# A change to a kernel

A Trainium2 kernel in raw Bass for eight cores. Each change is traced through the code before it is run; then its result is given, and at the end why.

## The inputs

From the reference program:

~~~python
kernel_name = 'mk_prb_d1_jaxref_2048_74f4a0'
def setup_inputs(seed: int = 0):
    np.random.seed(seed)
    _w = jnp.asarray
    def _L0_attn_setup():
        import jax, jax.numpy as jnp
        import numpy as np
        EPS = 1.1920929e-07
        def _rms(x):
            return x * jax.lax.rsqrt(jnp.mean(x * x, axis=-1, keepdims=True) + EPS)
        key = jax.random.key(seed)
        k0, k1, k2, k3 = jax.random.split(key, 4)
        B, S, D, DFF = (4, 2048, 2048, 8192)
        x = jax.random.normal(k0, (B, S, D), dtype=jnp.float32)
        w_qkv = jax.random.normal(k1, (3 * D, D), dtype=jnp.float32) * 0.02
        w_swiglu = jax.random.normal(k2, (2 * DFF, D), dtype=jnp.float32) * 0.02
        w_out = jax.random.normal(k3, (D, DFF), dtype=jnp.float32) * 0.02
        return {'x': x, 'w_qkv': w_qkv, 'w_swiglu': w_swiglu, 'w_out': w_out}
    _L0_attn_in = _L0_attn_setup()
    def _L0_ffn_setup():
        import jax, jax.numpy as jnp
        import numpy as np
        HIDDEN = 2048
        INTER = 8192
        SCALE = 64.0
        def fwht(x):
            orig_shape = x.shape
            n = orig_shape[-1]
            x = x.reshape(-1, n)
            h = 1
            while h < n:
                x = x.reshape(-1, n // (2 * h), 2, h)
                a, b = (x[:, :, 0, :], x[:, :, 1, :])
                x = jnp.stack([a + b, a - b], axis=2).reshape(-1, n)
                h *= 2
            return (x / jnp.sqrt(jnp.asarray(n, x.dtype))).reshape(orig_shape)
        key = jax.random.key(seed)
        ks = jax.random.split(key, 8)
        inp = jax.random.normal(ks[0], (4, 2048, HIDDEN), dtype=jnp.float32)
        SU_ug = jnp.where(jax.random.bernoulli(ks[1], 0.5, (HIDDEN,)), 1.0, -1.0).astype(jnp.float32)
        SU_dp = jnp.where(jax.random.bernoulli(ks[2], 0.5, (INTER,)), 1.0, -1.0).astype(jnp.float32)
        Wscale_ug = jax.random.uniform(ks[3], (2 * INTER,), jnp.float32, 0.5, 1.5)
        Wscale_dp = jax.random.uniform(ks[4], (HIDDEN,), jnp.float32, 0.5, 1.5)
        W_up = jax.random.normal(ks[5], (INTER, HIDDEN), dtype=jnp.float32) * 0.02
        W_gate = jax.random.normal(ks[6], (INTER, HIDDEN), dtype=jnp.float32) * 0.02
        W_down = jax.random.normal(ks[7], (HIDDEN, INTER), dtype=jnp.float32) * 0.02
        return {'input': inp, 'SU_ug': SU_ug, 'SU_dp': SU_dp, 'Wscale_ug': Wscale_ug, 'Wscale_dp': Wscale_dp, 'W_up': W_up, 'W_gate': W_gate, 'W_down': W_down}
    _L0_ffn_in = _L0_ffn_setup()
    _d = {
        "L0_attn_x": _L0_attn_in["x"],
        "L0_attn_w_qkv": _L0_attn_in["w_qkv"],
        "L0_attn_w_swiglu": _L0_attn_in["w_swiglu"],
        "L0_attn_w_out": _L0_attn_in["w_out"],
        "L0_ffn_SU_ug": _L0_ffn_in["SU_ug"],
        "L0_ffn_SU_dp": _L0_ffn_in["SU_dp"],
        "L0_ffn_Wscale_ug": _L0_ffn_in["Wscale_ug"],
        "L0_ffn_Wscale_dp": _L0_ffn_in["Wscale_dp"],
        "L0_ffn_W_up": _L0_ffn_in["W_up"],
        "L0_ffn_W_gate": _L0_ffn_in["W_gate"],
        "L0_ffn_W_down": _L0_ffn_in["W_down"],
    }
    _x0 = _d["L0_attn_x"]
    _d["L0_attn_x"] = jax.random.normal(jax.random.fold_in(jax.random.key(seed), 1), (2, 8192, 2048), dtype=_x0.dtype)
    del _x0
    return _d
~~~

## The kernel

This version passes the check below. Parts that the changes do not touch are left out, as marked.

~~~python
import numpy as np
import ml_dtypes
import concourse.bass as bass
import concourse.mybir as mybir
from contextlib import ExitStack
from concourse.bass_utils import run_bass_kernel_spmd
F32 = mybir.dt.float32
BF16 = mybir.dt.bfloat16
AF = mybir.ActivationFunctionType
ALU = mybir.AluOpType
D = 2048
T = 2048
NT = 4
TTK = 512
KCH = 16
NB = 48
NO = 16
# ... lines 18 to 27 left out
class Prog:
    def __init__(self, nc, es):
# ... lines 30 to 42 left out
        self.wdT = ap("wdT", [128, 128, 1024], F32, kind=inp)
# ... lines 44 to 52 left out
        self.xq_sp = ap("xq_sp", [NT, 128, KCH, TTK], BF16, kind=mid)
# ... lines 54 to 56 left out
        self.res_sp = ap("res_sp", [16, 128, T], F32, kind=mid)
        self.proj_sp = ap("proj_sp", [16, 128, T], F32, kind=mid)
        self.wdm_sp = ap("wdm_sp", [16, 128, 64 * 128], F32, kind=mid)
# ... lines 60 to 64 left out
        self.cmsk = sb("cmsk", [128, 4], F32)
# ... lines 66 to 73 left out
        self.bank = [es.enter_context(nc.psum_tensor(f"bank{i}", [128, TTK], F32)) for i in range(8)]
    def place(self, name, off, shape, dt):
        return self.nc.alloc_sbuf_tensor_at(name, shape, dt, offset=self.base + int(off))
    def at(self, name, kb, shape, dt):
        return self.place(name, (128 + kb) * KB, shape, dt)
    def sem(self, name):
        return self.es.enter_context(self.nc.semaphore(name))
    def sems(self, name, n):
        return [self.sem(f"{name}{i}") for i in range(n)]
    def w0(self, kc, c0, n):
        a = c0 // 512 * 8192 + kc * 512 + c0 % 512
        return self.big[:, a:a + n]
# ... lines 86 to 91 stand in the diff
        s = g.sem
        self.c_in = g.sems("f_c_in", 8)
        self.on_dv = s("f_on_dv")
        self.c_dv = s("f_c_dv")
        self.w_in = g.sems("f_w_in", 8)
        self.fm_in, self.tm_in = g.sems("f_fm_in", 5), g.sems("f_tm_in", 2)
# ... lines 98 to 103 stand in the diff
        self.os_dv, self.os_ac, self.ov_dv = s("o_os_dv"), s("o_os_ac"), s("o_ov_dv")
        self.odg_dv, self.ob_pe, self.ob_ac, self.os_st = s("o_dg_dv"), s("o_b_pe"), s("o_b_ac"), s("o_s_st")
        self.oxq_dv, self.oxq_st = s("o_xq_dv"), s("o_xq_st")
        self.rx_in, self.rx_dv, self.rx_st = g.sems("o_rx_in", 2), s("o_rx_dv"), g.sems("o_rx_st", 2)
        at = g.at
        self.xt = [at(f"f_xt{i}", 4 * i, [128, D], BF16) for i in range(2)]
        self.bco = at("f_bco", 8, [128, 512], F32)
        self.ot = [at(f"f_ot{i}", 10 + 2 * i, [128, TTK], F32) for i in range(2)]
        self.odg = at("f_odg", 10, [128, 640], F32)
        self.eye = at("f_eye", 14, [128, 128], F32)
        self.dg = at("f_dg", 14.5, [128, 128], F32)
        self.ones = at("f_ones", 15, [128, 128], F32)
        self.s0 = at("f_s0", 15.5, [128, 128], F32)
        self.acc_w = at("f_acc_w", 16, [128, D], F32)
        self.acc_kv = at("f_acc_kv", 24, [128, D], F32)
        self.xc = [at(f"f_xc{i}", 32 + 4 * i, [128, D], BF16) for i in range(5)]
        self.w = [at(f"f_w{i}", 52 + 4 * i, [128, D], BF16) for i in range(3)]
# ... lines 121 to 129 stand in the diff
        self.td = at("f_td", 74.5, [128, 16], F32)
# ... lines 131 to 152 stand in the diff
                q.wait_ge(self.st_dv, 4 * (b - 1))
            q.dma_start(out=self.xt[b % 2][:, :], in_=g.xf_tm[b]).then_inc(self.tm_in[b % 2], 16)
        def weight(i):
            half, c = divmod(i, 4)
            q.dma_start(out=g.big[:, 8192 * i:8192 * i + 8192], in_=g.wqkvT[1 + half, c]
                        ).then_inc(self.w_in[i], 16)
        tm(0)
        fm(0)
# ... lines 161 to 185 stand in the diff
    def sync(self, s):
        g = self.g
        def rx_load(o, i):
            n = 4 * o + i
            if n >= 2:
                s.wait_ge(self.rx_st[n % 2], 16 * (n // 2))
            s.dma_start(out=self.rx[n % 2][:, :], in_=g.xo_fm[o][:, 512 * i:512 * i + 512]
                        ).then_inc(self.rx_in[n % 2], 16)
        s.dma_start(out=self.eye[:, :], in_=g.eye[:, :]).then_inc(self.c_in[7], 16)
        s.dma_start(out=g.h128sb[:, :], in_=g.h128in[:, :]).then_inc(self.c_in[0], 16)
        s.dma_start(out=g.cmsk[:, :], in_=g.cmask[:, :]).then_inc(self.c_in[1], 16)
        s.dma_start(out=self.sudp[:, :], in_=g.su_dp2[:, :]).then_inc(self.c_in[2], 16)
        s.dma_start(out=g.suug[:, :], in_=g.su_ug2[:, :]).then_inc(self.c_in[3], 16)
# ... lines 199 to 275 stand in the diff
            s.wait_ge(self.st_dv, 4 * b + 3)
            s.activation(self.sm(b, 4), self.sm(b, 2), AF.Ln).then_inc(self.sm_ac, 1)
            s.wait_ge(self.sm_ac, 2 * b + 1)
            s.activation(self.sm(b, 5), self.sm(b, 4), AF.Exp, scale=-0.5).then_inc(self.sm_ac, 1)
        def own_scale(o):
            a = 5 * o
            s.wait_ge(self.os_dv, 4 * (o + 1))
            s.activation(self.os[:, 4:5], self.os[:, 2:3], AF.Ln).then_inc(self.os_ac, 1)
            s.activation(self.os[:, 5:6], self.os[:, 3:4], AF.Ln).then_inc(self.os_ac, 1)
            s.wait_ge(self.os_ac, a + 2)
# ... lines 286 to 310 stand in the diff
            s.activation(self.sm(b, 11), self.sm(b, 10), AF.Ln, scale=1.0 / D,
                         bias=self.sm(b, 3)).then_inc(self.sg_ac, 1)
# ... lines 313 to 327 stand in the diff
                    s.wait_ge(self.rx_dv, 8 * o)
                s.copy(self.bco[:, :], self.ps_b[:, :]).then_inc(self.ob_ac, 1)
# ... lines 330 to 332 left out
                s.copy(self.s0[:, :], self.ps_b[:, 0:128]).then_inc(self.ob_ac, 1)
    def vector(self, v):
        g = self.g
        def stats(b):
            v.wait_ge(self.tm_in[b % 2], 16 * (b // 2 + 1))
            for c in range(4):
                m = v.bn_stats(self.bn[:, 6 * c:6 * c + 6], self.xt[b % 2][:, 512 * c:512 * c + 512])
            m.then_inc(self.st_dv, 1)
            v.wait_ge(self.st_dv, 4 * b + 1)
            v.bn_aggr(self.sm(b, 0, 2), self.bn[:, 0:24]).then_inc(self.st_dv, 1)
            v.wait_ge(self.st_dv, 4 * b + 2)
            v.tensor_scalar(self.sm(b, 2), self.sm(b, 1), 1.0 + EPS_RMS, EPS_RMS * EPS_LN,
                            ALU.mult, ALU.add).then_inc(self.st_dv, 1)
            v.wait_ge(self.st_dv, 4 * b + 3)
            v.tensor_single_scalar(self.sm(b, 3), self.sm(b, 2), EPS_RMS, ALU.mult
                                   ).then_inc(self.st_dv, 1)
            if b >= 1:
                v.wait_ge(self.mb_pe, b)
            v.tensor_scalar_mul(self.dg[:, :], self.eye[:, :], self.sm(b, 0)).then_inc(self.dg_dv, 1)
        def centre(b):
# ... lines 353 to 359 stand in the diff
            for c in range(4):
                m = v.bn_stats(self.bn[:, 24 + 6 * c:30 + 6 * c], self.xo[:, 512 * c:512 * c + 512])
            m.then_inc(self.os_dv, 1)
            v.wait_ge(self.os_dv, 4 * o + 1)
            v.bn_aggr(self.os[:, 0:2], self.bn[:, 24:48]).then_inc(self.os_dv, 1)
            v.wait_ge(self.os_dv, 4 * o + 2)
            v.tensor_scalar(self.os[:, 2:3], self.os[:, 1:2], 1.0 + EPS_RMS, EPS_RMS * EPS_LN,
                            ALU.mult, ALU.add).then_inc(self.os_dv, 1)
            v.tensor_single_scalar(self.os[:, 3:4], self.os[:, 1:2], EPS_LN, ALU.add
                                   ).then_inc(self.os_dv, 1)
        def own_rows(o):
            v.wait_ge(self.os_ac, 5 * (o + 1))
            v.tensor_mul(self.os[:, 7:8], self.os[:, 0:1], self.os[:, 6:7]).then_inc(self.ov_dv, 1)
            v.tensor_single_scalar(self.os[:, 8:9], self.os[:, 11:12], 1.0, ALU.add
                                   ).then_inc(self.ov_dv, 1)
            v.tensor_mul(self.os[:, 9:10], self.os[:, 0:1], self.os[:, 11:12]).then_inc(self.ov_dv, 1)
# ... lines 376 to 378 left out
            for r in range(5):
                v.tensor_scalar_mul(self.odg[:, 128 * r:128 * r + 128], self.eye[:, :],
                                    self.os[:, 6 + r:7 + r]).then_inc(self.odg_dv, 1)
        def bcast(r):
            return self.bco[:, 128 * r:128 * r + 128].unsqueeze(1).to_broadcast([128, 4, 128])
        def own_xq(o):
            v.wait_ge(self.ofm_in, 16 * (o + 1))
            v.wait_ge(self.ob_ac, 2 * (o + 1))
            for i in range(4):
# ... lines 388 to 390 left out
                v.tensor_mul(t, x, bcast(0)).then_inc(self.oxq_dv, 1)
                v.wait_ge(self.oxq_dv, 2 * n + 1)
                v.tensor_sub(x, t, bcast(1)).then_inc(self.oxq_dv, 1)
        def own_res(o, i):
            n = 4 * o + i
            v.wait_ge(self.rx_in[n % 2], 16 * (n // 2 + 1))
            x = self.rx[n % 2][:, :].rearrange("p (k t) -> p k t", k=4)
            v.tensor_mul(x, x, bcast(2)).then_inc(self.rx_dv, 1)
            v.wait_ge(self.rx_dv, 2 * n + 1)
            v.tensor_sub(x, x, bcast(3)).then_inc(self.rx_dv, 1)
        def consts():
            v.memset(g.onesm[:, :], 1.0)
            v.memset(g.onesf[:, :], 1.0)
            v.memset(g.eps[:, 0:1], EPS_RMS)
            v.memset(g.eps[:, 1:2], 1e-6)
            v.wait_ge(self.c_in[4], 16)
            v.tensor_single_scalar(g.combu[:, :], self.tu[:, :], 64.0, ALU.mult).then_inc(self.c_dv, 1)
            v.wait_ge(self.c_in[2], 16)
            v.wait_ge(self.c_dv, 1)
            v.tensor_mul(g.combu[:, :], g.combu[:, :], self.sudp[:, :]).then_inc(self.c_dv, 1)
            v.wait_ge(self.c_in[5], 16)
            v.tensor_single_scalar(g.combg[:, :], self.tg[:, :], 64.0, ALU.mult).then_inc(self.c_dv, 1)
            v.wait_ge(self.c_in[6], 16)
# ... lines 414 to 423 stand in the diff
                                   ).then_inc(self.v_dv, 1)
            v.wait_ge(self.v_dv, n + 1)
            acc = self.acc_kv[:, 512 * c:512 * c + 512]
            if b == 0:
                v.tensor_copy(acc, self.wv[n % 2][:, :]).then_inc(self.a_dv, 1)
            else:
                v.tensor_add(acc, acc, self.wv[n % 2][:, :]).then_inc(self.a_dv, 1)
        def weights(b):
# ... lines 432 to 437 stand in the diff
        v.wait_ge(self.c_in[7], 16)
# ... lines 439 to 448 stand in the diff
                centre(b + 1)
            if first is not None:
# ... lines 451 to 465 stand in the diff
    return 32 * t + 16 + j
def gq(t, j):
# ... lines 468 to 470 left out
class Own:
    def __init__(self, g, f):
        self.g, self.f = g, f
        s = g.sem
        self.xq_in = g.sems("w_xq_in", 4)
        self.wq_in = g.sems("w_wq_in", 4)
        self.c_pe, self.cp_ac, self.sq_ac = s("w_c_pe"), s("w_cp_ac"), s("w_sq_ac")
# ... lines 478 to 481 left out
        self.r_st, self.r_in = g.sems("w_r_st", 2), s("w_r_in")
        self.z_dv, self.z_ac, self.y_dv, self.y_st = s("w_z_dv"), s("w_z_ac"), s("w_y_dv"), g.sems("w_y_st", 2)
        at = g.at
        self.slot = [at(f"w_slot{i}", 16 * i, [128, KCH * TTK], BF16) for i in range(2)]
        self.kb = at("w_kb", 32, [128, KCH * TTK], BF16)
# ... lines 487 to 498 left out
        self.ps_v = [g.bank[4], g.bank[5], g.bank[2]]
# ... lines 500 to 514 left out
    def sync(self, s):
        g, f = self.g, self.f
        def tile(t, dst, sem):
            s.dma_start(out=dst[:, :], in_=g.xq_sp[t].rearrange("p k t -> p (k t)")).then_inc(sem, 16)
# ... lines 519 to 522 left out
        s.wait_ge(f.oxq_st, 16 * NO)
        s.wait_ge(f.rx_st[0], 16 * 2 * NO)
        s.wait_ge(f.rx_st[1], 16 * 2 * NO)
        s.wait_ge(f.st_dv, 4 * NB)
        s.wait_ge(f.cen_dv, NB)
# ... lines 528 to 558 left out
    def tensor(self, pe):
        g, f = self.g, self.f
        def sums(n):
            j = n % KCH
            pe.wait_ge(self.sq_ac, n + 1)
# ... lines 564 to 567 left out
        def carries():
            pe.wait_ge(f.aw_dv, NB)
            pe.wait_ge(f.a_dv, 4 * NB)
# ... lines 571 to 574 left out
        def normed(n, w, x, bank):
            if n >= 3:
                pe.wait_ge(self.cp_ac, n - 2)
                pe.wait_ge(self.sq_ac, n - 2)
# ... lines 579 to 581 left out
        for t in range(NT):
            pe.wait_ge(self.xq_in[t % 2], 16 * (t // 2 + 1))
            for j in range(KCH):
                n = 16 * t + j
                if n == 0:
                    pe.wait_ge(f.e_ac, 4 * NB)
# ... lines 588 to 592 left out
            for j in range(KCH):
                n = 16 * t + j
                if n == 0:
                    pe.wait_ge(f.v_dv, 4 * NB)
# ... lines 597 to 624 left out
    def sigma(self, s, i):
# ... lines 626 to 628 left out
        s.activation(self.sig[:, :], self.ps_s[:, :], AF.Ln, scale=1.0 / D,
                     bias=self.g.eps[:, 0:1]).then_inc(self.sg_ac, 1)
# ... lines 631 to 635 left out
    def scalar(self, s):
# ... lines 637 to 643 left out
        def ratio(t, j):
            n = 16 * t + j
            s.wait_ge(self.sc_dv, 2 * (n + 1))
            s.copy(self.g.carry[:, j:j + 1], self.wc[n % 2][:, TTK - 1:TTK]).then_inc(self.rc_ac, 1)
            s.copy(self.g.carry[:, 16 + j:17 + j], self.kvc[n % 2][:, TTK - 1:TTK]).then_inc(self.rc_ac, 1)
            s.wait_ge(self.rc_ac, 4 * n + 1)
            s.activation(self.wc[n % 2][:, :], self.wc[n % 2][:, :], AF.Ln,
                         bias=self.g.eps[:, 1:2]).then_inc(self.rc_ac, 1)
# ... lines 652 to 654 left out
        def weight(t, j):
            n = 16 * t + j
            s.wait_ge(self.ks_dv, n + 1)
            s.activation(self.sl(self.kb, j), self.tmp[n % 2][:, :], AF.Exp).then_inc(self.x_ac, 1)
        for t in range(NT):
            for j in range(KCH):
# ... lines 661 to 663 left out
                else:
                    s.wait_ge(f.v_pe, 4 * NB)
# ... lines 666 to 714 left out
    def vector(self, v):
        g = self.g
        def scaled(t, j):
# ... lines 718 to 723 left out
            v.tensor_mul(self.tmp[n % 2][:, :], self.sl(self.kb, j), self.sig[:, :]).then_inc(self.ks_dv, 1)
        def value(t, j):
            n = 16 * t + j
            v.wait_ge(self.x_ac, n + 1)
            v.wait_ge(self.c_pe, gv(t, j) + 1)
            if n >= 8:
                v.wait_ge(self.sc_dv, 2 * (n - 7))
            v.tensor_mul(self.sl(self.wvr, n % 8), self.ps_v[n % 3][:, :], self.sl(self.kb, j)
                         ).then_inc(self.wv_dv, 1)
# ... lines 733 to 768 left out
        for t in range(1, NT):
            for j in range(8):
                self.query(v, t - 1, 2 * j)
                self.query(v, t - 1, 2 * j + 1)
                self.result(v, t - 1, 2 * j)
# ... lines 774 to 780 stand in the diff
def unit_done(n):
    m = n - WO
    if not 0 <= m < 3 * NPIECE or m % 3 == 0:
        return None
    return 2 * (m // 3) + m % 3 - 1
def xh_at(n, late):
    m = n - XO - late
    return m // 3 if m % 3 == 0 and 0 <= m < 3 * NXH else None
def slot_of(n):
    r, m = divmod(n, 192)
# ... lines 791 to 793 left out
class Ffn:
    def __init__(self, g, own):
# ... lines 796 to 798 left out
        self.w_in = g.sems("ff_w_in", RING)
        self.f_pe = s("ff_f_pe")
        self.sg_ac, self.mid_dv = s("ff_sg_ac"), s("ff_mid_dv")
# ... lines 802 to 815 stand in the diff
        self.ps_o = [g.bank[0], g.bank[1]]
        self.ps_h = [g.bank[3], g.bank[6]]
    def mid(self, k, t):
        return self.g.big[:, k * 1024 + t * TTK:k * 1024 + (t + 1) * TTK]
    def actt(self, k, t):
        return self.own.slot[1 - t][:, k * TTK:(k + 1) * TTK]
    @staticmethod
    def nmid(st, p, t):
        return 128 * (st // 2) + 2 * p + t
    @staticmethod
    def nout(st, oc, t):
        return 32 * (st // 2) + 2 * oc + t
    def gpsimd(self, q):
        g, own = self.g, self.own
        q.wait_ge(own.r_dv, 64)
        for n in range(NSLOT):
            st, h, i = slot_of(n)
            if n >= RING:
                q.wait_ge(self.f_pe, 2 * (n - RING + 1))
            if st in (0, 2):
                src = g.wswT[i]
            elif st in (4, 6):
                src = g.wugT[i]
            elif st in (1, 3):
# ... lines 840 to 846 stand in the diff
        g, own = self.g, self.own
        def act_load(src, h):
            for t in range(2):
                s.dma_start(out=own.slot[1 - t][:, :], in_=src[2 * h + t]).then_inc(self.act_in, 16)
        def base_load(m):
# ... lines 852 to 855 left out
            src = g.res_sp if st < 4 else g.proj_sp
            s.dma_start(out=self.ob[t][:, :], in_=src[oc][:, tt * TTK:(tt + 1) * TTK]).then_inc(self.b_in[t], 16)
        def store(m):
            st, oc, t = 2 * (m // 32) + 1, (m % 32) // 2, m % 2
            tt = 2 * (m // 32 % 2) + t
            s.wait_ge(self.ob_dv, m + 1)
# ... lines 862 to 871 stand in the diff
                s.wait_ge(self.xh_pe, 2 * x)
            s.dma_start(out=self.wb[0][:, :].rearrange("p (k t) -> p k t", k=KCH),
                        in_=g.xq_sp[tt][:, :, 64 * pc:64 * pc + 64]).then_inc(self.xh_in, 16)
            if x >= 2:
                s.wait_ge(self.xh_dv, 11 * (x - 2) + 3)
# ... lines 877 to 879 left out
        for n in range(NSLOT):
# ... lines 881 to 888 left out
            if x is not None and x + 1 < NXH:
                xh_load(x + 1)
            x = xh_at(n, 3)
            if x is not None:
                s.wait_ge(self.xh_dv, 11 * (x + 1))
# ... lines 894 to 902 stand in the diff
                    if st == 1:
                        act_load(g.y_sp, 1)
                    else:
                        s.wait_ge(self.xh_st, 16 * NXH)
# ... lines 907 to 909 left out
            if st % 2 == 1 and i % 4 == 3:
                oc = i // 4
                for t in range(2):
                    store(self.nout(st, oc, t))
# ... lines 914 to 938 stand in the diff
        g, own = self.g, self.own
        for n in range(NSLOT):
            st, h, i = slot_of(n)
            w = self.ring[n % RING]
            if i == 0 and st % 2 == 0 and st > 0:
                pe.wait_ge(self.act_in, 32 * (st // 2))
            pe.wait_ge(self.w_in[n % RING], 16 * (n // RING + 1))
            wk = lambda kc: w[:, kc * 128:(kc + 1) * 128]
# ... lines 947 to 973 left out
            if x is not None:
                pe.wait_ge(self.xh_dv, 11 * x + 1)
                if x == 0:
                    pe.wait_ge(own.sg_ac, 16)
                for c in range(2):
                    pe.matmul(self.ps_h[c][:, :], g.h128sb[:, :], self.wb[0][:, c * TTK:(c + 1) * TTK],
                              start=True, stop=True).then_inc(self.xh_pe, 1)
            u = unit_done(n - 1) if n >= 1 else None
            if u is not None and u >= NPIECE:
                k = u - NPIECE
                pe.wait_ge(self.wd_dv, 6 * (u + 1))
                if k >= 1:
                    pe.wait_ge(self.wd_ac, 2 * k)
                for c in range(2):
                    pe.matmul(self.ps_h[c][:, :], g.h128sb[:, :], self.wb[k % 2][:, c * TTK:(c + 1) * TTK],
# ... lines 989 to 994 stand in the diff
                own.sigma(s, 7)
            if st % 2 == 0 and i % 2 == 1:
                p = i // 2
                for t in range(2):
# ... lines 999 to 1004 left out
                    else:
                        s.activation(self.sg[t][:, :], self.ps_g[t][:, :], AF.Silu,
                                     scale=g.combg[:, p:p + 1]).then_inc(self.sg_ac, 1)
            if 1 <= n < 17:
                own.act_sigmoid(s, 48 + n - 1)
# ... lines 1010 to 1021 stand in the diff
            u, r = divmod(o, 6)
            s, d = divmod(r, 2)
            first = self.wx[2 * (u % 2)]
            other = self.wx[2 * (u % 2) + 1] if u < NPIECE else self.wx[1]
            src = other if s == 1 else first
            dst = first if s == 1 else other
            if s == 2 and u >= NPIECE:
                dst = self.wb[u % 2]
                if u < NPIECE + 2:
                    v.wait_ge(self.wm_st[1], 16 * 64)
                else:
                    v.wait_ge(self.wd_pe, 2 * (u - NPIECE - 1))
            if r == 0 and 2 <= u <= NPIECE + 1:
                v.wait_ge(self.wm_st[u % 2 if u < NPIECE else 0], 16 * (min(u, NPIECE) // 2))
            width = 128 * 2 ** s
            i3 = src[:, :].rearrange("p (b two w) -> p b two w", two=2, w=width)
            o3 = dst[:, :].rearrange("p (b two w) -> p b two w", two=2, w=width)
            if o == 0:
                v.wait_ge(self.xh_dv, 11 * NXH)
            if r == 0:
                v.wait_ge(self.wd_in[u % 2], 16 * (u // 2 + 1))
            if o >= 1:
                v.wait_ge(self.wd_dv, o - d)
            if d == 0:
                v.tensor_add(o3[:, :, 0, :], i3[:, :, 0, :], i3[:, :, 1, :]).then_inc(self.wd_dv, 1)
            else:
                v.tensor_sub(o3[:, :, 1, :], i3[:, :, 0, :], i3[:, :, 1, :]).then_inc(self.wd_dv, 1)
        def xh_scale(x):
            v.wait_ge(self.xh_in, 32 * (x + 1))
            w = self.wb[0][:, :].rearrange("p (k t) -> p k t", k=KCH)
            v.tensor_mul(w, w, g.suug[:, :].unsqueeze(2).to_broadcast([128, KCH, 64])
                         ).then_inc(self.xh_dv, 1)
        def xh_leave(x, c):
            v.wait_ge(self.xh_pe, 2 * x + c + 1)
            s0 = self.s0[:, 64 * (x % 2):64 * (x % 2) + 64].unsqueeze(1).to_broadcast([128, 8, 64])
            v.tensor_mul(self.wx[0][:, c * TTK:(c + 1) * TTK].rearrange("p (k t) -> p k t", k=8),
                         self.ps_h[c][:, :].rearrange("p (k t) -> p k t", k=8), s0
                         ).then_inc(self.xh_dv, 1)
        def xh_stage(x, r):
            src = self.wx[r % 2]
            dst = self.wb[1] if r == 3 else self.wx[1 - r % 2]
            if r == 3 and x >= 1:
                v.wait_ge(self.xh_st, 16 * x)
            i3 = src[:, :].rearrange("p (b two w) -> p b two w", two=2, w=64 * 2 ** r)
            o3 = dst[:, :].rearrange("p (b two w) -> p b two w", two=2, w=64 * 2 ** r)
            v.wait_ge(self.xh_dv, 11 * x + 3 + 2 * r)
            v.tensor_add(o3[:, :, 0, :], i3[:, :, 0, :], i3[:, :, 1, :]).then_inc(self.xh_dv, 1)
            v.tensor_sub(o3[:, :, 1, :], i3[:, :, 0, :], i3[:, :, 1, :]).then_inc(self.xh_dv, 1)
# ... lines 1070 to 1153 left out
def _tile_w(wT):
    K, O = wT.shape
    kc, oc = K // 128, O // 128
    t = wT.reshape(kc, 128, oc, 128).transpose(2, 1, 0, 3)
    return np.ascontiguousarray(t)
def _prep_inputs(L0_attn_x, L0_attn_w_qkv, L0_attn_w_swiglu, L0_attn_w_out,
# ... lines 1160 to 1177 left out
    wdT = f(np.asarray(L0_ffn_W_down, np.float32).reshape(16, 128, 8, 8, 128)
# ... lines 1179 to 1197 left out
        m.update(xf_fm=xf_fm, xf_tm=xf_tm, xo_fm=f(xfm[b, NO * l:NO * l + NO]),
                 xo_tm=f(xtm[b, NO * l:NO * l + NO]), cmask=cm)
# ... lines 1200 to 1210 left out
~~~

## The check

Each version is built for the chip and then run in the instruction-level simulator with its race detector on. The run must end, and the outputs must be finite and agree with the reference within bounds. A version can fail by a data race, a semaphore race, a deadlock, NaN or inf, wrong values, a read of memory that it has not written, or a refusal by the build. The simulator fills memory that was never written with NaN and refuses most reads of bytes that still belong to an earlier tile.

## Change 1, to the kernel above

~~~diff
--- before.py
+++ after.py
@@ -86,6 +86,7 @@
     def w1(self, kc, c0, n):
         a = 32768 + c0 // 512 * 8192 + kc * 512 + c0 % 512
         return self.big[:, a:a + n]
+LEAD = 3
 class Foreign:
     def __init__(self, g):
         self.g = g
@@ -98,6 +99,7 @@
         self.st_dv, self.sm_ac = s("f_st_dv"), s("f_sm_ac")
         self.dg_dv, self.mb_pe = s("f_dg_dv"), s("f_mb_pe")
         self.cen_dv = s("f_cen_dv")
+        self.kr_ac = s("f_kr_ac")
         self.k_pe, self.sq_ac, self.sg_ac, self.e_ac = s("f_k_pe"), s("f_sq_ac"), s("f_sg_ac"), s("f_e_ac")
         self.v_pe, self.v_dv, self.a_dv, self.aw_dv = s("f_v_pe"), s("f_v_dv"), s("f_a_dv"), s("f_aw_dv")
         self.otm_in, self.ofm_in = s("o_tm_in"), s("o_fm_in")
@@ -121,9 +123,9 @@
         self.wv = [at(f"f_wv{i}", 64 + 2 * i, [128, TTK], F32) for i in range(2)]
         self.rx = [at(f"f_rx{i}", 68 + 2 * i, [128, TTK], F32) for i in range(2)]
         self.junk = at("f_junk", 72, [128, TTK], BF16)
-        self.smt = at("f_smt", 73, [128, 64], F32)
-        self.bn = at("f_bn", 73.25, [128, 48], F32)
-        self.os = at("f_os", 73.5, [128, 16], F32)
+        self.smt = at("f_smt", 73, [128, 128], F32)
+        self.bn = at("f_bn", 73.5, [128, 48], F32)
+        self.os = at("f_os", 73.75, [128, 16], F32)
         self.xo = at("f_xo", 74, [128, D], BF16)
         self.tu = at("f_tu", 74, [128, 64], F32)
         self.tg = at("f_tg", 74.25, [128, 64], F32)
@@ -131,22 +133,20 @@
         self.sudp = at("f_sudp", 74.75, [128, 64], F32)
         self.ps_k = g.bank[0:4]
         self.ps_v = g.bank[4:6]
-        self.ps_m = g.bank[6][:, 0:128]
-        self.ps_b = g.bank[7]
+        self.ps_m = [g.bank[6 + i][:, 0:128] for i in range(2)]
+        self.ps_b = g.bank[6]
     def sm(self, b, k, n=1):
-        c = 16 * (b % 4) + k
+        c = 16 * (b % 8) + k
         return self.smt[:, c:c + n]
     @staticmethod
-    def own_first(b):
-        return (b - 3) // 2 if b >= 3 and b % 2 == 1 and (b - 3) // 2 < NO else None
-    @staticmethod
-    def own_second(b):
-        return (b - 4) // 2 if b >= 4 and b % 2 == 0 and (b - 4) // 2 < NO else None
+    def own_at(b, step):
+        o, r = divmod(b - 5 - step, 2)
+        return o if r == 0 and 0 <= o < NO else None
     def gpsimd(self, q):
         g = self.g
         def fm(b):
             if b >= 5:
-                q.wait_ge(self.v_pe, 4 * (b - 4))
+                q.wait_ge(self.v_pe, 4 * max(b - 4, LEAD))
             q.dma_start(out=self.xc[b % 5][:, :], in_=g.xf_fm[b]).then_inc(self.fm_in[b % 5], 16)
         def tm(b):
             if b >= 2:
@@ -161,25 +161,34 @@
         weight(0)
         tm(1)
         fm(1)
-        for i in range(1, 4):
-            weight(i)
-        for i in range(4, 8):
-            weight(i)
-            if i == 4:
-                fm(2)
-                tm(2)
-        for b in range(NB):
+        tm(2)
+        fm(2)
+        weight(1)
+        weight(2)
+        weight(3)
+        tm(3)
+        fm(3)
+        weight(4)
+        weight(5)
+        tm(4)
+        fm(4)
+        weight(6)
+        weight(7)
+        for b in range(5, 7):
+            tm(b)
+            fm(b)
+        for b in range(LEAD + 1, NB):
             if b + 3 < NB:
                 fm(b + 3)
                 tm(b + 3)
-            o = self.own_first(b + 1)
+            o = self.own_at(b + 1, 0)
             if o is not None:
                 if o == 0:
                     q.wait_ge(self.c_dv, 4)
                 else:
                     q.wait_ge(self.oxq_st, 16 * o)
                 q.dma_start(out=self.xo[:, :], in_=g.xo_tm[o]).then_inc(self.otm_in, 16)
-            o = self.own_first(b)
+            o = self.own_at(b, 0)
             if o is not None:
                 q.wait_ge(self.os_dv, 4 * o + 1)
                 q.dma_start(out=self.xo[:, :], in_=g.xo_fm[o]).then_inc(self.ofm_in, 16)
@@ -199,77 +208,105 @@
         s.dma_start(out=self.tu[:, :], in_=g.wscu2[:, :]).then_inc(self.c_in[4], 16)
         s.dma_start(out=self.tg[:, :], in_=g.wscg2[:, :]).then_inc(self.c_in[5], 16)
         s.dma_start(out=self.td[:, :], in_=g.wscdp2[:, :]).then_inc(self.c_in[6], 16)
-        for b in range(NB):
-            o = self.own_first(b)
+        def rx_store(o, i):
+            n = 4 * o + i
+            s.wait_ge(self.rx_dv, 2 * (n + 1))
+            s.dma_start(out=g.res_sp[4 * i:4 * i + 4, :, 128 * o:128 * o + 128].rearrange(
+                "c p t -> p c t"),
+                in_=self.rx[n % 2][:, :].rearrange("p (c t) -> p c t", c=4)
+                ).then_inc(self.rx_st[n % 2], 16)
+        rx_load(0, 0)
+        rx_load(0, 1)
+        for b in range(LEAD + 1, NB):
+            o, x, r = (self.own_at(b, i) for i in range(3))
+            if x is not None:
+                s.wait_ge(self.oxq_dv, 8 * (x + 1))
+                s.dma_start(out=g.xq_sp[x // 4][:, :, 128 * (x % 4):128 * (x % 4) + 128],
+                            in_=self.xo[:, :].rearrange("p (k t) -> p k t", k=KCH)
+                            ).then_inc(self.oxq_st, 16)
+                for i in range(2):
+                    rx_store(x, i)
+                    rx_load(x, i + 2)
+            if r is not None:
+                for i in range(2, 4):
+                    rx_store(r, i)
+                    if r + 1 < NO:
+                        rx_load(r + 1, i - 2)
             if o is not None:
-                rx_load(o, 0)
-                rx_load(o, 1)
                 s.wait_ge(self.ob_ac, 2 * (o + 1))
                 s.dma_start(out=g.s0_sp[o], in_=self.s0[:, :]).then_inc(self.os_st, 16)
-            o = self.own_second(b)
-            if o is not None:
-                s.wait_ge(self.oxq_dv, 8 * (o + 1))
-                s.dma_start(out=g.xq_sp[o // 4][:, :, 128 * (o % 4):128 * (o % 4) + 128],
-                            in_=self.xo[:, :].rearrange("p (k t) -> p k t", k=KCH)
-                            ).then_inc(self.oxq_st, 16)
-                for i in range(4):
-                    n = 4 * o + i
-                    s.wait_ge(self.rx_dv, 2 * (n + 1))
-                    s.dma_start(out=g.res_sp[4 * i:4 * i + 4, :, 128 * o:128 * o + 128].rearrange(
-                        "c p t -> p c t"),
-                        in_=self.rx[n % 2][:, :].rearrange("p (c t) -> p c t", c=4)
-                        ).then_inc(self.rx_st[n % 2], 16)
-                    if i < 2:
-                        rx_load(o, i + 2)
     def tensor(self, pe):
         g = self.g
-        def keys(b):
-            pe.wait_ge(self.cen_dv, b + 1)
-            for c in range(4):
-                if b == 0:
-                    pe.wait_ge(self.w_in[c], 16)
-                else:
-                    pe.wait_ge(self.e_ac, 4 * (b - 1) + c + 1)
-                for kc in range(KCH):
-                    m = pe.matmul(self.ps_k[c][:, :], self.xc[b % 5][:, 128 * kc:128 * kc + 128],
-                                  g.w0(kc, 512 * c, 512), start=(kc == 0), stop=(kc == KCH - 1))
-                m.then_inc(self.k_pe, 1)
+        def keys(b, c, bank):
+            for kc in range(KCH):
+                m = pe.matmul(bank[:, :], self.xc[b % 5][:, 128 * kc:128 * kc + 128],
+                              g.w0(kc, 512 * c, 512), start=(kc == 0), stop=(kc == KCH - 1))
+            m.then_inc(self.k_pe, 1)
+        def values(b, c, n):
+            if n >= 2:
+                pe.wait_ge(self.v_dv, n - 1)
+            for kc in range(KCH):
+                m = pe.matmul(self.ps_v[n % 2][:, :], self.xc[b % 5][:, 128 * kc:128 * kc + 128],
+                              g.w1(kc, 512 * c, 512), start=(kc == 0), stop=(kc == KCH - 1))
+            m.then_inc(self.v_pe, 1)
         def spread(b):
             pe.wait_ge(self.dg_dv, b + 1)
-            if b >= 1:
-                pe.wait_ge(self.cen_dv, b)
-            pe.matmul(self.ps_m, self.ones[:, :], self.dg[:, :], start=True, stop=True
+            if b >= 2:
+                pe.wait_ge(self.cen_dv, b - 1)
+            o = self.own_at(b - 3, 0)
+            if o is not None:
+                pe.wait_ge(self.ob_ac, 2 * (o + 1))
+            pe.matmul(self.ps_m[b % 2], self.ones[:, :], self.dg[:, :], start=True, stop=True
                       ).then_inc(self.mb_pe, 1)
         def own_spread(o, i):
             pe.wait_ge(self.odg_dv, 5 * (o + 1))
+            pe.wait_ge(self.cen_dv, 2 * o + 7)
             if o or i:
                 pe.wait_ge(self.ob_ac, 2 * o + i)
             w = 128 if i else 512
             pe.matmul(self.ps_b[:, 0:w], self.ones[:, :], self.odg[:, 512 * i:512 * i + w],
                       start=True, stop=True).then_inc(self.ob_pe, 1)
-        def values(b, o):
-            for c in range(4):
-                n = 4 * b + c
-                if o is not None and c >= 2:
-                    own_spread(o, c - 2)
-                if b == 0:
-                    pe.wait_ge(self.w_in[4 + c], 16)
-                if n >= 2:
-                    pe.wait_ge(self.v_dv, n - 1)
-                for kc in range(KCH):
-                    m = pe.matmul(self.ps_v[n % 2][:, :], self.xc[b % 5][:, 128 * kc:128 * kc + 128],
-                                  g.w1(kc, 512 * c, 512), start=(kc == 0), stop=(kc == KCH - 1))
-                m.then_inc(self.v_pe, 1)
         pe.wait_ge(self.on_dv, 1)
         spread(0)
         spread(1)
-        for b in range(NB):
-            keys(b)
-            if b + 2 < NB:
-                spread(b + 2)
-            if b >= 1:
-                values(b - 1, self.own_first(b))
-        values(NB - 1, None)
+        for c in range(4):
+            pe.wait_ge(self.w_in[c], 16)
+            for b in range(LEAD):
+                n = LEAD * c + b
+                if c == 0:
+                    pe.wait_ge(self.cen_dv, b + 1)
+                if n >= 4:
+                    pe.wait_ge(self.kr_ac, n - 3)
+                keys(b, c, self.ps_k[n % 4])
+                if c == 0 and b == 0:
+                    spread(2)
+            if c == 2:
+                spread(3)
+        pe.wait_ge(self.cen_dv, LEAD + 1)
+        for c in range(4):
+            pe.wait_ge(self.w_in[4 + c], 16)
+            for b in range(LEAD):
+                values(b, c, LEAD * c + b)
+            if c == 0:
+                pe.wait_ge(self.kr_ac, 4 * LEAD)
+            keys(LEAD, c, self.ps_k[c])
+            if c == 2:
+                spread(4)
+        for b in range(LEAD + 1, NB + 1):
+            if b < NB:
+                pe.wait_ge(self.cen_dv, b + 1)
+                for c in range(4):
+                    pe.wait_ge(self.e_ac, 4 * (b - 1) + c + 1)
+                    keys(b, c, self.ps_k[c])
+                if b == LEAD + 1:
+                    spread(5)
+                if b + 2 < NB:
+                    spread(b + 2)
+            o = self.own_at(b, 0)
+            for c in range(4):
+                if o is not None and c >= 2:
+                    own_spread(o, c - 2)
+                values(b - 1, c, 4 * (b - 1) + c)
     def scalar(self, s):
         g = self.g
         def scale(b):
@@ -286,25 +323,13 @@
             s.activation(self.os[:, 6:7], self.os[:, 4:5], AF.Exp, scale=-0.5).then_inc(self.os_ac, 1)
             s.activation(self.os[:, 11:12], self.os[:, 5:6], AF.Exp, scale=-0.5).then_inc(self.os_ac, 1)
             s.activation(self.os[:, 12:13], self.os[:, 4:5], AF.Exp, scale=0.5).then_inc(self.os_ac, 1)
-        def square(b, c):
-            s.wait_ge(self.k_pe, 4 * b + c + 1)
-            if b or c:
-                s.wait_ge(self.sq_ac, 4 * b + c)
-            s.activation(self.junk[:, :], self.ps_k[c][:, :], AF.Square,
+        def square(b, c, n, bank):
+            s.wait_ge(self.k_pe, n + 1)
+            if n:
+                s.wait_ge(self.sq_ac, n)
+            s.activation(self.junk[:, :], bank[:, :], AF.Square,
                          accum_out=self.sm(b, 6 + c)).then_inc(self.sq_ac, 1)
-        scale(0)
-        scale(1)
-        for b in range(NB):
-            square(b, 0)
-            square(b, 1)
-            if b + 2 < NB:
-                scale(b + 2)
-            square(b, 2)
-            o = self.own_first(b)
-            if o is not None:
-                own_scale(o)
-            square(b, 3)
-            s.wait_ge(self.sq_ac, 4 * (b + 1))
+        def factor(b):
             s.activation(self.junk[:, 0:4], self.sm(b, 6, 4), AF.Copy,
                          accum_out=self.sm(b, 10)).then_inc(self.sg_ac, 1)
             s.wait_ge(self.sg_ac, 3 * b + 1)
@@ -313,15 +338,44 @@
             s.wait_ge(self.sg_ac, 3 * b + 2)
             s.activation(self.sm(b, 12), self.sm(b, 11), AF.Exp, scale=-0.5).then_inc(self.sg_ac, 1)
             s.wait_ge(self.sg_ac, 3 * b + 3)
-            if b == 0:
-                s.wait_ge(self.c_in[1], 16)
-            if b >= 3:
-                s.wait_ge(self.v_dv, 4 * (b - 2))
-                s.wait_ge(self.aw_dv, b - 2)
+        def weight(b, c, src):
+            s.activation(self.w[b % 3][:, 512 * c:512 * c + 512], src, AF.Exp,
+                         scale=self.sm(b, 12), bias=g.cmsk[:, b // 16:b // 16 + 1]).then_inc(self.e_ac, 1)
+        for b in range(LEAD):
+            scale(b)
+        for c in range(4):
+            for b in range(LEAD):
+                n = LEAD * c + b
+                square(b, c, n, self.ps_k[n % 4])
+                s.copy(self.w[b][:, 512 * c:512 * c + 512], self.ps_k[n % 4][:, :]).then_inc(self.kr_ac, 1)
+        s.wait_ge(self.c_in[1], 16)
+        s.wait_ge(self.sq_ac, 4 * LEAD)
+        s.wait_ge(self.kr_ac, 4 * LEAD)
+        for b in range(LEAD):
+            factor(b)
             for c in range(4):
-                s.activation(self.w[b % 3][:, 512 * c:512 * c + 512], self.ps_k[c][:, :], AF.Exp,
-                             scale=self.sm(b, 12), bias=g.cmsk[:, b // 16:b // 16 + 1]
-                             ).then_inc(self.e_ac, 1)
+                weight(b, c, self.w[b][:, 512 * c:512 * c + 512])
+        scale(LEAD)
+        for b in range(LEAD, NB):
+            square(b, 0, 4 * b, self.ps_k[0])
+            square(b, 1, 4 * b + 1, self.ps_k[1])
+            if b == LEAD:
+                scale(4)
+            elif b == LEAD + 1:
+                scale(5)
+            if b > LEAD and b + 2 < NB:
+                scale(b + 2)
+            square(b, 2, 4 * b + 2, self.ps_k[2])
+            o = self.own_at(b, 0)
+            if o is not None:
+                own_scale(o)
+            square(b, 3, 4 * b + 3, self.ps_k[3])
+            s.wait_ge(self.sq_ac, 4 * (b + 1))
+            factor(b)
+            s.wait_ge(self.v_dv, 4 * max(b - 2, LEAD))
+            s.wait_ge(self.aw_dv, b - 2)
+            for c in range(4):
+                weight(b, c, self.ps_k[c][:, :])
             if o is not None:
                 s.wait_ge(self.ob_pe, 2 * o + 1)
                 if o >= 1:
@@ -353,7 +407,7 @@
             v.wait_ge(self.mb_pe, b + 1)
             v.wait_ge(self.fm_in[b % 5], 16 * (b // 5 + 1))
             x = self.xc[b % 5][:, :].rearrange("p (k t) -> p k t", k=KCH)
-            v.tensor_sub(x, x, self.ps_m.unsqueeze(1).to_broadcast([128, KCH, 128])
+            v.tensor_sub(x, x, self.ps_m[b % 2].unsqueeze(1).to_broadcast([128, KCH, 128])
                          ).then_inc(self.cen_dv, 1)
         def own_stats(o):
             v.wait_ge(self.otm_in, 16 * (o + 1))
@@ -414,10 +468,8 @@
             v.tensor_single_scalar(g.combdp[:, :], self.td[:, :], 64.0, ALU.mult).then_inc(self.c_dv, 1)
             v.wait_ge(self.c_in[0], 16)
             v.wait_ge(self.c_in[3], 16)
-        def value(b, c):
-            n = 4 * b + c
+        def value(b, c, n):
             v.wait_ge(self.v_pe, n + 1)
-            v.wait_ge(self.e_ac, n + 1)
             v.wait_ge(self.sm_ac, 2 * (b + 1))
             v.scalar_tensor_tensor(self.wv[n % 2][:, :], self.ps_v[n % 2][:, :], self.sm(b, 5),
                                    self.w[b % 3][:, 512 * c:512 * c + 512], ALU.mult, ALU.mult
@@ -432,6 +484,7 @@
             if b == 0:
                 v.tensor_copy(self.acc_w[:, :], self.w[0][:, :]).then_inc(self.aw_dv, 1)
             else:
+                v.wait_ge(self.aw_dv, b)
                 v.tensor_add(self.acc_w[:, :], self.acc_w[:, :], self.w[b % 3][:, :]
                              ).then_inc(self.aw_dv, 1)
         v.memset(self.ones[:, :], 1.0).then_inc(self.on_dv, 1)
@@ -439,10 +492,28 @@
         stats(0)
         stats(1)
         centre(0)
-        for b in range(NB + 1):
+        stats(2)
+        centre(1)
+        centre(2)
+        consts()
+        stats(3)
+        centre(3)
+        v.wait_ge(self.e_ac, 4 * LEAD)
+        for b in range(LEAD):
+            weights(b)
+        for c in range(4):
+            for b in range(LEAD):
+                value(b, c, LEAD * c + b)
+            if c == 1:
+                stats(4)
+            if c == 2:
+                centre(4)
+        for b in range(LEAD + 1, NB + 1):
+            if b == LEAD + 1:
+                stats(5)
             if b + 2 < NB:
                 stats(b + 2)
-            first, second = self.own_first(b), self.own_second(b)
+            first, second, third = (self.own_at(b, i) for i in range(3))
             if first is not None:
                 own_stats(first)
             if b + 1 < NB:
@@ -451,15 +522,14 @@
                 own_rows(first)
             if second is not None:
                 own_xq(second)
-            if b == 0:
-                consts()
-            if b >= 1:
-                v.wait_ge(self.e_ac, 4 * b)
-                weights(b - 1)
-                for c in range(4):
-                    value(b - 1, c)
-                    if second is not None:
-                        own_res(second, c)
+            v.wait_ge(self.e_ac, 4 * b)
+            weights(b - 1)
+            for c in range(4):
+                value(b - 1, c, 4 * (b - 1) + c)
+                if second is not None and c % 2 == 1:
+                    own_res(second, c // 2)
+                if third is not None and c < 2:
+                    own_res(third, 2 + c)
 def gk(t, j):
     return 32 * t + j
 def gv(t, j):
@@ -774,7 +844,7 @@
                 self.result(v, t - 1, 2 * j + 1)
 NSLOT = 768
 NPIECE = 128
-RING = 5
+RING = 4
 NXH = 32
 XO = 18
 WO = XO + 3 * NXH + 3
@@ -802,14 +872,14 @@
         self.b_in, self.ob_dv, self.ob_st = g.sems("ff_b_in", 2), s("ff_ob_dv"), g.sems("ff_ob_st", 2)
         self.xh_in, self.xh_dv, self.xh_pe, self.xh_st = s("xh_in"), s("xh_dv"), s("xh_pe"), s("xh_st")
         self.wm_st, self.wd_in, self.wd_dv = g.sems("ff_wm_st", 2), g.sems("ff_wd_in", 2), s("ff_wd_dv")
-        self.wd_pe, self.wd_ac, self.wd_st = s("ff_wd_pe"), s("ff_wd_ac"), s("ff_wd_st")
+        self.wd_pe, self.wd_ac, self.wd_st = s("ff_wd_pe"), s("ff_wd_ac"), g.sems("ff_wd_st", 2)
         at = g.at
-        self.ring = [at(f"ff_ring{i}", kb, [128, 2048], BF16) for i, kb in enumerate((52, 56, 60, 64, 48))]
+        self.ring = [at(f"ff_ring{i}", kb, [128, 2048], BF16) for i, kb in enumerate((52, 56, 60, 64))]
         self.sg = [at(f"ff_sg{i}", 32 + 2 * i, [128, TTK], F32) for i in range(2)]
         self.ob = [at(f"ff_ob{i}", 36 + 2 * i, [128, TTK], F32) for i in range(2)]
         self.wx = [at(f"ff_wx{i}", kb, [128, 1024], F32) for i, kb in enumerate((40, 44, 68, 72))]
         self.wb = [at(f"ff_wb{i}", 72 + 2 * i, [128, 1024], BF16) for i in range(2)]
-        self.we = at("ff_we", 76, [128, 1024], BF16)
+        self.we = [at(f"ff_we{i}", kb, [128, 1024], BF16) for i, kb in enumerate((76, 48))]
         self.s0 = at("ff_s0", 76, [128, 128], F32)
         self.ps_u = [g.bank[4], g.bank[5]]
         self.ps_g = [g.bank[2], g.bank[7]]
@@ -840,7 +910,8 @@
                 src = g.woutT[i // 4][:, 16 * (i % 4):16 * (i % 4) + 16, :]
             else:
                 if st == 5 and i % 4 == 0:
-                    q.wait_ge(self.wd_st, 16 * 8 * (i // 4 + 1))
+                    for k in range(2):
+                        q.wait_ge(self.wd_st[k], 16 * 4 * (i // 4 + 1))
                 src = g.wdh_sp[i // 4][:, 2048 * (i % 4):2048 * (i % 4) + 2048]
             q.dma_start(out=self.ring[n % RING][:, :], in_=src).then_inc(self.w_in[n % RING], 16)
     def sync(self, s):
@@ -862,10 +933,6 @@
             dst = g.proj_sp[oc][:, tt * TTK:(tt + 1) * TTK] if st < 4 else g.out_fm[oc * 128:(oc + 1) * 128,
                                                            tt * TTK:(tt + 1) * TTK]
             s.dma_start(out=dst, in_=self.ob[t][:, :]).then_inc(self.ob_st[t], 16)
-        def unit_load(u):
-            src = g.wdT[u] if u < NPIECE else g.wdm_sp[(u - NPIECE) // 8][
-                :, 1024 * (u % 8):1024 * (u % 8) + 1024]
-            s.dma_start(out=self.wx[2 * (u % 2)][:, :], in_=src).then_inc(self.wd_in[u % 2], 16)
         def xh_load(x):
             tt, pc = divmod(x, 8)
             if x >= 1:
@@ -894,9 +961,6 @@
                 s.dma_start(out=g.xh_sp[x // 8][:, :, 64 * (x % 8):64 * (x % 8) + 64],
                             in_=self.wb[1][:, :].rearrange("p (k t) -> p k t", k=KCH)
                             ).then_inc(self.xh_st, 16)
-                if x == NXH - 1:
-                    unit_load(0)
-                    unit_load(1)
             if st % 2 == 1 and i == 0:
                 if st < 7:
                     s.wait_ge(self.f_pe, 2 * n)
@@ -914,25 +978,12 @@
                 if oc < 15:
                     for t in range(2):
                         base_load(self.nout(st, oc + 1, t))
-            u = unit_done(n)
-            if u is not None:
-                s.wait_ge(self.wd_dv, 6 * (u + 1))
-                if u >= NPIECE - 2 and u <= NPIECE:
-                    for i in range(2):
-                        s.wait_ge(self.wm_st[i], 16 * (63 if u < NPIECE else 64))
-                if u + 2 < 2 * NPIECE:
-                    unit_load(u + 2)
-                if u < NPIECE:
-                    s.dma_start(out=g.wdm_sp[u // 8].rearrange("p (a k o) -> p a k o", a=8, k=8)[
-                        :, :, u % 8, :],
-                        in_=self.wx[2 * (u % 2) + 1][:, :].rearrange("p (a o) -> p a o", a=8)
-                        ).then_inc(self.wm_st[u % 2], 16)
             u = unit_done(n - 2) if n >= 2 else None
             if u is not None and u >= NPIECE:
                 k = u - NPIECE
                 s.wait_ge(self.wd_ac, 2 * (k + 1))
                 s.dma_start(out=g.wdh_sp[k // 8][:, 1024 * (k % 8):1024 * (k % 8) + 1024],
-                            in_=self.we[:, :]).then_inc(self.wd_st, 16)
+                            in_=self.we[k % 2][:, :]).then_inc(self.wd_st[k % 2], 16)
         s.wait_ge(self.ob_st[0], 16 * 64)
         s.wait_ge(self.ob_st[1], 16 * 64)
     def tensor(self, pe):
@@ -989,6 +1040,10 @@
                               start=True, stop=True).then_inc(self.wd_pe, 1)
     def scalar(self, s):
         g, own = self.g, self.own
+        def unit_load(u):
+            src = g.wdT[u] if u < NPIECE else g.wdm_sp[(u - NPIECE) // 8][
+                :, 1024 * (u % 8):1024 * (u % 8) + 1024]
+            s.dma_start(out=self.wx[2 * (u % 2)][:, :], in_=src).then_inc(self.wd_in[u % 2], 16)
         for n in range(NSLOT):
             st, h, i = slot_of(n)
             if n == 0:
@@ -1010,12 +1065,29 @@
             u = unit_done(n - 1) if n >= 1 else None
             if u is not None and u >= NPIECE:
                 k = u - NPIECE
-                if k >= 1:
-                    s.wait_ge(self.wd_st, 16 * k)
+                if k >= 2:
+                    s.wait_ge(self.wd_st[k % 2], 16 * (k // 2))
                 for c in range(2):
                     s.wait_ge(self.wd_pe, 2 * k + c + 1)
-                    s.activation(self.we[:, c * TTK:(c + 1) * TTK], self.ps_h[c][:, :], AF.Copy,
+                    s.activation(self.we[k % 2][:, c * TTK:(c + 1) * TTK], self.ps_h[c][:, :], AF.Copy,
                                  scale=C2).then_inc(self.wd_ac, 1)
+            if n == WO - 2:
+                s.wait_ge(self.xh_dv, 11 * NXH)
+                unit_load(0)
+                unit_load(1)
+            u = unit_done(n)
+            if u is not None:
+                s.wait_ge(self.wd_dv, 6 * (u + 1))
+                if u >= NPIECE - 2 and u <= NPIECE:
+                    for i in range(2):
+                        s.wait_ge(self.wm_st[i], 16 * (63 if u < NPIECE else 64))
+                if u + 2 < 2 * NPIECE:
+                    unit_load(u + 2)
+                if u < NPIECE:
+                    s.dma_start(out=g.wdm_sp[u // 8].rearrange("p (a k o) -> p a k o", a=8, k=8)[
+                        :, :, u % 8, :],
+                        in_=self.wx[2 * (u % 2) + 1][:, :].rearrange("p (a o) -> p a o", a=8)
+                        ).then_inc(self.wm_st[u % 2], 16)
     def vector(self, v):
         g, own = self.g, self.own
         def transform(o):
~~~

### Trace

**Step 1. Hunks in order.**
- `LEAD = 3` and semaphore `f_kr_ac` are added. `smt` grows to 128 columns; `bn` and `os` move.
- `ps_m` becomes banks 6 and 7, `ps_b` becomes bank 6, and `sm` indexes by `b % 8`. `own_at` replaces `own_first`/`own_second`.
- gpsimd: new prologue order; `fm` waits `v_pe` at `4 * max(b - 4, LEAD)`.
- sync: `rx` loads and stores are spread over two trips.
- tensor, scalar, vector: blocks 0 to 2 run column by column, with raw keys parked in `w`; own work moves later.
- Ffn: `RING` 4; `we` doubled (76 and 48); `wd_st` doubled. `unit_load` and the `wdm_sp` stores move from sync to scalar.

**Step 2. Small tables.** `smt` is 512 B at 73 to 73.5. `bn` is 192 B at 73.5, `os` starts at 73.75 and `xo` at 74, so nothing overlaps. With `b % 8`, `stats(b+2)` overwrites block b-6, whose last reader `value(b-6)` is earlier on the same engine.

**Step 3. Lead keys.** n = 3c+b. For n=4 the PE waits `kr_ac` 1, the copy of n=0 out of bank 0; n=11 waits 8, the copy of n=7 out of bank 3. The square of the same bank precedes the copy in ScalarE's strict FIFO. `keys(3, c)` follows `kr_ac` 12, and its `k_pe` of 13 to 16 matches `square(3, c, 12 + c)`. `keys(4, c)` waits `e_ac` 13+c, which is `weight(3, c)`. The banks are covered.

**Step 4. Does the lead deadlock?** `centre(2)` needs `spread(2)`, issued after `keys(0,0)`. `spread(3)`, after column 2, needs `stats(3)`, which follows `consts()`. Scalar's factors need only finished keys, so vector's `e_ac` 12 arrives. `spread(4)` needs `stats(4)`, placed after value column 1, and `tm(4)` needs `st_dv` 12. `fm(5)` needs `v_pe` 12, and `centre(5)` first runs in trip 4. No cycle.

**Step 5. Lead values.** `e_ac` 12 covers all `w` reads. Does `acc_kv` for b=1 read b=0's write too early? Between them `v.wait_ge(self.v_dv, n + 1)` waits for the multiply issued after that write, on an in-order queue. Consecutive `acc_w` adds get `v.wait_ge(self.aw_dv, b)`. `weight(3)` rewrites `w[0]` after `v_dv` 12 and `aw_dv` 1. The parked keys are bf16, which adds under half a percent to keys in three of 48 blocks; that looks small.

**Step 6. Bank 6 shared by `ps_m[0]` and `ps_b`.** Own o runs at b=2o+5. For o=0 the last even spread is `spread(6)`; `own_spread` waits `cen_dv` 7, which is `centre(6)`. The next even one, `spread(8)`, gets `own_at(5, 0)` = 0 and waits `ob_ac` 2, both scalar copies. At o=15 the pair is `cen_dv` 37 and `spread(38)`, `ob_ac` 32. No collision.

**Step 7. Own pipeline.** `own_xq(0)` runs at b=6, with `own_res(0,0)` and `(0,1)` in that trip and `(0,2)`, `(0,3)` at b=7. Scalar overwrites `bco` at b=7 after `rx_dv` 8, reached after `value(6,1)`; the PE issues that before `own_spread(1,1)`. Sync at b=7 stores n=2 and 3 and loads n=4 and 5 before waiting `ob_ac` 4. gpsimd's `oxq_st` 16 at b=6 needs vector trip 6, whose `tm(8)` and `fm(7)` are already issued. No cycle; the final `rx_st` counts are 32 each.

**Step 8. Ring and `we`.** `we[1]` takes 2 KiB at 48, the freed ring slot. For k=2, scalar waits `wd_st[0]` 16, the k=0 store. gpsimd waits 64 on each semaphore per eight pieces: four even and four odd. One store per semaphore is in flight. This agrees.

**Step 9. Unit loads on the ACT queue: progress.** `WO` = 18+96+3 = 117, so units 0 and 1 load at n=115 after `xh_dv` 352. `unit_load(u + 2)` follows `wd_dv` 6(u+1), when the first buffer is free. Scalar's wait at slot n comes after its own activations of that slot. The vector loop is left out, but the printed waits show no cycle.

**Step 10. What did the removed sync lines order?** They stood just after the last `xh_sp` store, on the same queue. That store reads `wb[1]`, at 74 to 76. `wx` has bases `(40, 44, 68, 72)`, so `wx[3]` spans 72 to 76 and contains `wb[1]`. Unit 1 uses `other = self.wx[2 * (u % 2) + 1]`, that is `wx[3]`, and its first stage (o=6) writes it.

Which wait stands between the store's read and that write?
- `xh_stage` waits `xh_st` at 16x before rewriting `wb[1]`. For x=31 that is 496, covering stores 0 to 30 and not 31.
- `if o == 0: v.wait_ge(self.xh_dv, 11 * NXH)` waits for vector's own production of `wb[1]`, not the store.
- The `wm_st` wait needs `2 <= u`, so unit 1 has none.
- At o=6, r is 0: the waits are `wd_in[1]` at 16, and `wd_dv` at 6.

**Step 11. Old and new meaning of `wd_in[1]`.** Before, sync issued the store and then `unit_load(1)` on one queue. The Trainium skill's DMA page states that within one queue of one SDMA engine a later completed descriptor implies that an earlier one has finished reading. With both transfers spread over 16 engines, `wd_in[1]` = 16 therefore covered the store's read of `wb[1]`.

Now `unit_load(1)` is issued by scalar at n=115 after `s.wait_ge(self.xh_dv, 11 * NXH)`, the same value that releases the sync store. The two DMAs are on different rows, SP and ACT. The same page says SDMA engines round-robin between queue rows and that nothing orders DMAs across engines. The load can complete while the store has not read `wb[1]`, or even before sync issues it.

**Step 12. Is there an indirect order?** The printed full wait `s.wait_ge(self.xh_st, 16 * NXH)` is on sync in the odd-stage branch, before a later `act_load`. Stage 1 takes the other arm (`act_load(g.y_sp, 1)`), so that wait comes long after unit 1 at about n=118. Ring loads on gpsimd depend on `f_pe` and `own.r_dv`, not `xh_st`. Some vector lines are left out; `transform`, which holds this unit's waits, is printed whole and has none on `xh_st`.

**Step 13. Rest of the move.** `wx[0]` and `wx[2]` are loaded after `xh_dv` 352, and earlier sync history reaches vector through `xh_in`. `unit_load(128)` waits 63 on both `wm_st`; at u=128 the wait is 64. These close.

**Step 14. Weighing.** The Foreign rewrite closes everywhere that was traced. The one unclosed access is unit 1's write of `wx[3]` over `wb[1]` while the last `xh_sp` store may still read it; the removed ordering was the shared sync queue. The forecast is a data race between that DMA read on the SP queue and the vector write. The remaining doubt is an unseen wait in the vector lines left out.

Verdict before the run: it fails with a data race (chance of passing: 20 in 100).

### Result

The version failed with a data race.

~~~text
RaceCondition: Single-core race (core 0)
WRITE(ff_wx3_107) without proper synchronization with prior op READ(ff_wb1_109) that updates xh_st to 512, but this WRITE only waited on xh_st >= 496. The prior op is SDMA packets on HWDGE queue of SP (qSPDynamicHW) engines 0,1,2,3,4,5,6,7,8,9,10,11,12,13,14,15 (#371 on engine 0).
Prior Instruction I-852 :  SP DMACopy out=[dt.bfloat16@xh_sp_set+3146176:[[512, 2048], [1, 1], [1, 64]]] in=[dt.bfloat16@ff_wb1_109_set:[[1024, 128], [64, 16], [1, 64]]] queue=qSPDynamicHW mode=Copy oob_is_err=True cce_op=AluOpType.bypass single_packet=False ant_dge_precooked=False  update:S[xh_st]+=16
Current Instruction I-44244 : DVE TensorTensor out=[dt.float32@ff_wx3_107_set:[[1024, 128], [256, 4], [1, 128]]] in=[dt.float32@ff_wx2_106_set:[[1024, 128], [256, 4], [1, 128]], dt.float32@ff_wx2_106_set+128:[[1024, 128], [256, 4], [1, 128]]] op=AluOpType.add  update:S[ff_wd_dv]++1
~~~

## Trying a fix

Steps 10 and 11 found this fault. `ff_wx3` is the first-stage target of unit 1, `ff_wb1` the source of store 31. `xh_st` 496 is the `16 * x` wait at x=31; store 31 brings 512. Moving both unit loads to scalar set it off. Waiting for 512 in `transform` covers every later write over `wb[1]`.

~~~diff
--- before.py
+++ after.py
@@ -1111,4 +1111,5 @@
             if o == 0:
                 v.wait_ge(self.xh_dv, 11 * NXH)
+                v.wait_ge(self.xh_st, 16 * NXH)
             if r == 0:
                 v.wait_ge(self.wd_in[u % 2], 16 * (u // 2 + 1))
~~~

The count 512 is the total of all 32 stores, so the vector engine writes `wx[3]` only after the last read of `wb[1]`. Sync issues store 31 at n=114, needing only `xh_dv` 352, which vector produces before `transform(0)`; no cycle shows. No space or count changes. The `wm_st` and `wd_st` waits also add up. The remaining risk is a later fault around the moved DMAs that this race hid, or a conflict in lines left out. Chance of passing: 87 in 100.

The patched version passed the check.

The run confirms that `xh_st` 512 on vector clears the race and no second fault shows; the patched version was not run on a chip. The patch cures the fault. Standing at `o == 0`, it also holds unit 0, whose six operations write `wx[0]` and `wx[1]`, so their overlap with the last store is given up. The forecast's absence of a cycle rested partly on left-out lines of the loops. No other place to mend shows.

## Why change 1 failed

The Trainium skill's DMA page gives the deciding rule: a later descriptor's completion implies earlier reads only within one queue of one SDMA engine, and nothing orders different engines. Before the change, sync issued the last store and then both unit loads on one queue, so `wd_in[0]`, which vector waits for at o=0, and after it `wd_in[1]` both carried that order to vector. The fault needed both loads to leave the sync queue, not `unit_load(1)` alone.

On a chip, engines serve the queue rows round-robin. It could therefore store overwritten bytes (not run).

The trace in hindsight. The forecast was right, and steps 10 and 11 decided it. Steps 2 and 6 hold on a recount: `value(b-6)` runs in trip b-5 or earlier, so before `stats(b+2)` of trip b, and the numbers 7, 37 and 38 are correct.

Step 5's "looks small" for the bf16 keys was a guess; the patched version keeps them and passes, which settles it for the check. Step 9 rested on the left-out vector loop; the message shows the run reaching o=6, and the patched version's pass settles progress after that. Step 12's doubt about unseen waits is settled by the message: none had brought vector past the earlier count.

To carry over. When a DMA moves from one issuing queue to another, list the earlier DMAs on the old queue whose reads its completion used to cover, and check that something still orders those reads before the next writer of those bytes, for example a wait for the full count of their own semaphore.
